# Rewrite of the helper that allocates and registers each phase's semaphores

A Trainium2 kernel in raw Bass, reviewed for correctness before it was run.

## The reference

~~~python
import numpy as np
import jax
import jax.numpy as jnp
def _softmax(x, axis=-1):
    return jax.nn.softmax(x, axis=axis)
def _gelu(x):
    return jax.nn.gelu(x, approximate=True)
def _silu(x):
    return jax.nn.silu(x)
def _sigmoid(x):
    return jax.nn.sigmoid(x)
def _layernorm(x, axis=-1, eps=1e-05):
    m = jnp.mean(x, axis=axis, keepdims=True)
    v = jnp.var(x, axis=axis, keepdims=True)
    return (x - m) / jnp.sqrt(v + eps)
def _scatter_add(tgt, idx, src, axis=0):
    return tgt.at[idx].add(src)
def _segment_sum(src, seg, n):
    return jax.ops.segment_sum(src, seg, n)
kernel_name = 'mk_gps_d1_gnn_r8_d0a8af'
def setup_inputs(seed: int=0):
    np.random.seed(seed)
    _w = jnp.asarray
    def _rec_inputs():
        import jax
        import jax.numpy as jnp
        _gk = jax.random.key(seed)
        x = -0.0003713 + 1 * jax.random.normal(jax.random.fold_in(_gk, 1), (6250, 256), jnp.float32)
        src = jax.random.randint(jax.random.fold_in(_gk, 2), (100000,), 0, 6250, jnp.int32)
        dst = jax.random.randint(jax.random.fold_in(_gk, 3), (100000,), 0, 6250, jnp.int32)
        _o = jnp.argsort(dst, stable=True)
        src = src[_o]
        dst = dst[_o]
        edge_attr_18 = 0.00023367 + 0.999922 * jax.random.normal(jax.random.fold_in(_gk, 11), (100000, 18), jnp.float32)
        return (x, src, dst, edge_attr_18)
    x, src, dst, edge_attr_18 = _rec_inputs()
    def _L0_gnn_setup():
        import jax, jax.numpy as jnp
        import numpy as np
        N, E = (6250, 100000)
        DIM, H, D = (256, 16, 8)
        DH = D * H
        IN_RPE = 18
        SCALE = D ** (-0.5)
        EPS = 1e-16
        def _segment_softmax(compat, s, num_nodes):
            m = jax.ops.segment_max(compat, s, num_segments=num_nodes)
            ex = jnp.exp(compat - m[s])
            den = jax.ops.segment_sum(ex, s, num_segments=num_nodes)
            return ex / (den[s] + EPS)
        key = jax.random.key(seed)
        ks = jax.random.split(key, 10)
        x = jax.random.normal(ks[0], (N, DIM), dtype=jnp.float32)
        edge_index = jax.random.randint(ks[1], (2, E), 0, N, dtype=jnp.int64)
        edge_attr = jax.random.normal(ks[2], (E, IN_RPE), dtype=jnp.float32)
        Wqkv = jax.random.normal(ks[3], (DIM, 2 * DH + DIM), dtype=jnp.float32) * DIM ** (-0.5)
        bqkv = jnp.zeros((2 * DH + DIM,), dtype=jnp.float32)
        Wk_rpe = jax.random.normal(ks[4], (IN_RPE, DH), dtype=jnp.float32) * IN_RPE ** (-0.5)
        bk_rpe = jnp.zeros((DH,), dtype=jnp.float32)
        Wq_rpe = jax.random.normal(ks[5], (IN_RPE, DH), dtype=jnp.float32) * IN_RPE ** (-0.5)
        bq_rpe = jnp.zeros((DH,), dtype=jnp.float32)
        return {'x': x, 'edge_index': edge_index, 'edge_attr': edge_attr, 'Wqkv': Wqkv, 'bqkv': bqkv, 'Wk_rpe': Wk_rpe, 'bk_rpe': bk_rpe, 'Wq_rpe': Wq_rpe, 'bq_rpe': bq_rpe}
    _L0_gnn_all = _L0_gnn_setup()
    _L0_gnn_in = {k: v for k, v in _L0_gnn_all.items() if k in ('Wqkv', 'bqkv', 'Wk_rpe', 'bk_rpe', 'Wq_rpe', 'bq_rpe')}
    del _L0_gnn_all
    def _L0_mix_setup():
        import jax, jax.numpy as jnp
        import numpy as np
        A, Bc, Cc = (0.5, 1.0, 1.0)
        H = 8
        EPS = 1e-12
        def _normalize(t):
            n = jnp.linalg.norm(t, axis=-1, keepdims=True)
            return t / jnp.maximum(n, EPS)
        key = jax.random.key(seed)
        ks = jax.random.split(key, 5)
        B, N, C = (8, 256, 256)
        D = C // H
        x = jax.random.normal(ks[0], (B, N, C), dtype=jnp.float32)
        Wqkv = jax.random.normal(ks[1], (3 * H * D, C), dtype=jnp.float32) * 0.02
        bqkv = jnp.zeros((3 * H * D,), dtype=jnp.float32)
        Wproj = jax.random.normal(ks[2], (C, H * D), dtype=jnp.float32) * 0.02
        bproj = jnp.zeros((C,), dtype=jnp.float32)
        temperature = jnp.ones((1, H, 1, 1), dtype=jnp.float32)
        return {'x': x, 'Wqkv': Wqkv, 'bqkv': bqkv, 'Wproj': Wproj, 'bproj': bproj, 'temperature': temperature}
    _L0_mix_all = _L0_mix_setup()
    _L0_mix_in = {k: v for k, v in _L0_mix_all.items() if k in ('Wqkv', 'bqkv', 'Wproj', 'bproj', 'temperature')}
    del _L0_mix_all
    def _L0_ffn_setup():
        import jax, jax.numpy as jnp
        import numpy as np
        BN_EPS = 0.001
        def _bn(h, g, b, m, v):
            return g * (h - m) * jax.lax.rsqrt(v + BN_EPS) + b
        key = jax.random.key(seed)
        ks = jax.random.split(key, 8)
        B, F, Df = (256, 64, 256)
        E, H, D = (8, 256, 256)
        s1 = 1.0 / np.sqrt(Df)
        s2 = 1.0 / np.sqrt(H)
        return {'x': jax.random.normal(ks[0], (B, F, Df), jnp.float32), 'Wr': jax.random.normal(ks[1], (Df, E), jnp.float32) * s1, 'br': jnp.zeros((E,), jnp.float32), 'W1': jax.random.normal(ks[2], (E, Df, H), jnp.float32) * s1, 'b1': jnp.zeros((E, H), jnp.float32), 'g1': jnp.ones((E, H), jnp.float32), 'be1': jnp.zeros((E, H), jnp.float32), 'm1': jnp.zeros((E, H), jnp.float32), 'v1': jnp.ones((E, H), jnp.float32), 'W2': jax.random.normal(ks[3], (E, H, H), jnp.float32) * s2, 'b2': jnp.zeros((E, H), jnp.float32), 'g2': jnp.ones((E, H), jnp.float32), 'be2': jnp.zeros((E, H), jnp.float32), 'm2': jnp.zeros((E, H), jnp.float32), 'v2': jnp.ones((E, H), jnp.float32), 'Wo': jax.random.normal(ks[4], (E, H, D), jnp.float32) * s2, 'bo': jnp.zeros((E, D), jnp.float32)}
    _L0_ffn_all = _L0_ffn_setup()
    _L0_ffn_in = {k: v for k, v in _L0_ffn_all.items() if k in ('Wr', 'br', 'W1', 'b1', 'g1', 'be1', 'm1', 'v1', 'W2', 'b2', 'g2', 'be2', 'm2', 'v2', 'Wo', 'bo')}
    del _L0_ffn_all
    return {'x': x, 'src': src, 'dst': dst, 'edge_attr_18': edge_attr_18, 'L0_gnn_Wqkv': _L0_gnn_in['Wqkv'], 'L0_gnn_bqkv': _L0_gnn_in['bqkv'], 'L0_gnn_Wk_rpe': _L0_gnn_in['Wk_rpe'], 'L0_gnn_bk_rpe': _L0_gnn_in['bk_rpe'], 'L0_gnn_Wq_rpe': _L0_gnn_in['Wq_rpe'], 'L0_gnn_bq_rpe': _L0_gnn_in['bq_rpe'], 'L0_mix_Wqkv': _L0_mix_in['Wqkv'], 'L0_mix_bqkv': _L0_mix_in['bqkv'], 'L0_mix_Wproj': _L0_mix_in['Wproj'], 'L0_mix_bproj': _L0_mix_in['bproj'], 'L0_mix_temperature': _L0_mix_in['temperature'], 'L0_ffn_Wr': _L0_ffn_in['Wr'], 'L0_ffn_br': _L0_ffn_in['br'], 'L0_ffn_W1': _L0_ffn_in['W1'], 'L0_ffn_b1': _L0_ffn_in['b1'], 'L0_ffn_g1': _L0_ffn_in['g1'], 'L0_ffn_be1': _L0_ffn_in['be1'], 'L0_ffn_m1': _L0_ffn_in['m1'], 'L0_ffn_v1': _L0_ffn_in['v1'], 'L0_ffn_W2': _L0_ffn_in['W2'], 'L0_ffn_b2': _L0_ffn_in['b2'], 'L0_ffn_g2': _L0_ffn_in['g2'], 'L0_ffn_be2': _L0_ffn_in['be2'], 'L0_ffn_m2': _L0_ffn_in['m2'], 'L0_ffn_v2': _L0_ffn_in['v2'], 'L0_ffn_Wo': _L0_ffn_in['Wo'], 'L0_ffn_bo': _L0_ffn_in['bo']}
def reference(x, src, dst, edge_attr_18, L0_gnn_Wqkv, L0_gnn_bqkv, L0_gnn_Wk_rpe, L0_gnn_bk_rpe, L0_gnn_Wq_rpe, L0_gnn_bq_rpe, L0_mix_Wqkv, L0_mix_bqkv, L0_mix_Wproj, L0_mix_bproj, L0_mix_temperature, L0_ffn_Wr, L0_ffn_br, L0_ffn_W1, L0_ffn_b1, L0_ffn_g1, L0_ffn_be1, L0_ffn_m1, L0_ffn_v1, L0_ffn_W2, L0_ffn_b2, L0_ffn_g2, L0_ffn_be2, L0_ffn_m2, L0_ffn_v2, L0_ffn_Wo, L0_ffn_bo):
    import jax
    import jax.numpy as jnp
    def _L0_gnn_ref(x, edge_index, edge_attr, Wqkv, bqkv, Wk_rpe, bk_rpe, Wq_rpe, bq_rpe):
        import jax, jax.numpy as jnp
        import numpy as np
        N, E = (6250, 100000)
        DIM, H, D = (256, 16, 8)
        DH = D * H
        IN_RPE = 18
        SCALE = D ** (-0.5)
        EPS = 1e-16
        def _segment_softmax(compat, s, num_nodes):
            m = jax.ops.segment_max(compat, s, num_segments=num_nodes)
            ex = jnp.exp(compat - m[s])
            den = jax.ops.segment_sum(ex, s, num_segments=num_nodes)
            return ex / (den[s] + EPS)
        n = x.shape[0]
        e = edge_index.shape[1]
        qkv = x @ Wqkv + bqkv
        q = qkv[:, :DH].reshape(n, H, D)
        k = qkv[:, DH:2 * DH].reshape(n, H, D)
        v = qkv[:, 2 * DH:].reshape(n, H, DIM // H)
        s, t = (edge_index[0], edge_index[1])
        qe = q[s] * SCALE
        ke = k[t]
        ke = ke + (edge_attr @ Wk_rpe + bk_rpe).reshape(e, H, D)
        qe = qe + (edge_attr @ Wq_rpe + bq_rpe).reshape(e, H, D)
        compat = jnp.einsum('ehd,ehd->eh', qe, ke)
        attn = _segment_softmax(compat, s, n)
        msg = (v[t] * attn[..., None]).reshape(e, DIM)
        out = jax.ops.segment_sum(msg, s, num_segments=n)
        return out
    def _L0_mix_ref(x, Wqkv, bqkv, Wproj, bproj, temperature):
        import jax, jax.numpy as jnp
        import numpy as np
        A, Bc, Cc = (0.5, 1.0, 1.0)
        H = 8
        EPS = 1e-12
        def _normalize(t):
            n = jnp.linalg.norm(t, axis=-1, keepdims=True)
            return t / jnp.maximum(n, EPS)
        B, N, C = x.shape
        D = C // H
        scale = float(D) ** 0.25
        qkv = (x @ Wqkv.T + bqkv).reshape(B, N, 3, H, D)
        qkv = jnp.transpose(qkv, (2, 0, 3, 1, 4))
        q, k, v = (qkv[0], qkv[1], qkv[2])
        q = q * scale
        v1 = jnp.concatenate([jnp.ones((B, H, N, 1), dtype=v.dtype), v], axis=-1)
        qn = _normalize(q) * (scale * temperature)
        kn = _normalize(k) * scale
        vN = v1 / N
        kv_mod = jnp.einsum('bhni,bhnj,bhne->bhije', kn, kn, vN)
        kv = jnp.einsum('bhnd,bhne->bhde', kn, vN)
        vsum = jnp.sum(vN, axis=-2)[:, :, None, :]
        y = A * jnp.einsum('bhni,bhnj,bhije->bhne', qn, qn, kv_mod) + scale ** 2 * Bc * jnp.einsum('bhnd,bhde->bhne', qn, kv) + scale ** 4 * Cc * vsum
        y_norm, y = (y[..., :1], y[..., 1:])
        y = y / y_norm
        out = jnp.transpose(y, (0, 2, 1, 3)).reshape(B, N, H * D)
        return out @ Wproj.T + bproj
    def _L0_ffn_ref(x, Wr, br, W1, b1, g1, be1, m1, v1, W2, b2, g2, be2, m2, v2, Wo, bo):
        import jax, jax.numpy as jnp
        import numpy as np
        BN_EPS = 0.001
        def _bn(h, g, b, m, v):
            return g * (h - m) * jax.lax.rsqrt(v + BN_EPS) + b
        feat = jnp.mean(x, axis=0)
        w = jax.nn.softmax(feat @ Wr + br, axis=-1)
        h = jnp.einsum('bfd,edh->bfeh', x, W1) + b1
        h = jax.nn.relu(_bn(h, g1, be1, m1, v1))
        h = jnp.einsum('bfeh,ehk->bfek', h, W2) + b2
        h = jax.nn.relu(_bn(h, g2, be2, m2, v2))
        y = jnp.einsum('bfeh,ehd->bfed', h, Wo) + bo
        return jnp.einsum('bfed,fe->bfd', y, w)
    edge_index = jnp.stack([src, dst])
    xn = _layernorm(x, axis=-1)
    x = x + _L0_gnn_ref(xn, edge_index, edge_attr_18, L0_gnn_Wqkv, L0_gnn_bqkv, L0_gnn_Wk_rpe, L0_gnn_bk_rpe, L0_gnn_Wq_rpe, L0_gnn_bq_rpe) + _L0_mix_ref(xn[None], L0_mix_Wqkv, L0_mix_bqkv, L0_mix_Wproj, L0_mix_bproj, L0_mix_temperature)[0]
    x = x + _L0_ffn_ref(_layernorm(x, axis=-1)[None], L0_ffn_Wr, L0_ffn_br, L0_ffn_W1, L0_ffn_b1, L0_ffn_g1, L0_ffn_be1, L0_ffn_m1, L0_ffn_v1, L0_ffn_W2, L0_ffn_b2, L0_ffn_g2, L0_ffn_be2, L0_ffn_m2, L0_ffn_v2, L0_ffn_Wo, L0_ffn_bo)[0]
    return x
_drawn_inputs = setup_inputs
def setup_inputs(seed=0):
    import zlib
    import numpy as np
    out = dict(_drawn_inputs(seed))
    spreads = {'L0_gnn_bqkv': (0.0, 0.1),
     'L0_gnn_bk_rpe': (0.0, 0.1),
     'L0_gnn_bq_rpe': (0.0, 0.1),
     'L0_mix_bqkv': (0.0, 0.344),
     'L0_mix_bproj': (0.0, 0.1),
     'L0_mix_temperature': (1.0, 0.6),
     'L0_ffn_br': (0.0, 0.304),
     'L0_ffn_b1': (0.0, 0.403),
     'L0_ffn_g1': (1.0, 0.2),
     'L0_ffn_be1': (0.0, 0.416),
     'L0_ffn_m1': (0.0, 0.404),
     'L0_ffn_v1': (1.0, 0.6),
     'L0_ffn_b2': (0.0, 0.289),
     'L0_ffn_g2': (1.0, 0.2),
     'L0_ffn_be2': (0.0, 0.303),
     'L0_ffn_m2': (0.0, 0.299),
     'L0_ffn_v2': (1.0, 0.6),
     'L0_ffn_bo': (0.0, 0.1)}
    factors = {'L0_mix_Wqkv': 37.023}
    for name, (base, spread) in spreads.items():
        noise = np.random.default_rng([zlib.crc32(name.encode()), seed]).standard_normal(out[name].shape)
        drawn = base * np.exp(spread * noise) if base else spread * noise
        out[name] = jnp.asarray(drawn.astype(out[name].dtype))
    for name, factor in factors.items():
        out[name] = (out[name] * factor).astype(out[name].dtype)
    return out
~~~

## The kernel before

This version passed the check below.

Parts that the change does not touch are left out, as marked.

~~~python
from contextlib import ExitStack
import numpy as np
import concourse.bass as bass
from concourse import mybir
F32 = mybir.dt.float32
BF16 = mybir.dt.bfloat16
I32 = mybir.dt.int32
ALU = mybir.AluOpType
ACT = mybir.ActivationFunctionType
AX = mybir.AxisListType.X
ENG = mybir.EngineType
P = 128
N, D = 6250, 256
NB = 50
NP = NB * P
HB = 49
E = 100000
ET = 784
EP = ET * P
FAKE = HB * P - 1
CH = 8
STEPS = 104
SLOTS = CH * STEPS * P
REC = 32
R_ONE, R_T, R_S, R_LO = 18, 19, 20, 21
GH, GD = 16, 8
MH, MD = 8, 32
ND = 17
PAIRS = ND * MD + MD + 1
NE = 8
CB = 5
NEG = -1.0e38
MSCALE = float(MD) ** 0.25
C_ID, C_IOTA, C_BEFORE, C_AFTER = 0, 128, 256, 384
C_SEL = 512
C_P = C_SEL + 7 * 128
C_MASK = C_P + 1
C_TILE = C_MASK + NB
C_END = C_TILE + CH * STEPS
def constants():
    c = np.zeros((P, C_END), np.float32)
    r = np.arange(P)
    c[:, C_ID:C_ID + P] = np.eye(P)
    c[:, C_IOTA:C_IOTA + P] = r[None, :]
    c[:, C_BEFORE:C_BEFORE + P] = r[None, :] < r[:, None]
    c[:, C_AFTER:C_AFTER + P] = r[:, None] < r[None, :]
    sel = c[:, C_SEL:C_SEL + 7 * P].reshape(P, 7, P)
    i = np.arange(MD)
    for part in range(3):
        for dd in range(4):
            sel[part * MD + i, 0, dd * MD + i] = 1
            for j in range(4):
                sel[part * MD + (i + 4 * j + dd) % MD, 1 + j, dd * MD + i] = 1
        sel[part * MD + i, 5, i] = 1
        sel[part * MD + (i + 16) % MD, 6, i] = 1
        sel[part * MD + i, 6, MD + i] = 1
    sel[96, 5, MD:2 * MD + 1] = 1
    sel[96, 6, 2 * MD] = 1
    c[:, C_P] = r
    node = np.arange(NP).reshape(NB, P).T
    c[:, C_MASK:C_MASK + NB] = (node < N) / np.float32(N)
    tile = np.arange(CH)[None, :] * STEPS + np.arange(STEPS)[:, None]
    c[:, C_TILE:C_END] = tile.reshape(-1)[None, :]
    return c
class Space:
    def __init__(self, arena, at, end):
        self.arena, self.at, self.end = arena, at, end
    def f32(self, *shape, dt=None):
        n = int(np.prod(shape))
        assert self.at + n <= self.end, (self.at, n, self.end)
        ap = self.arena[:, self.at:self.at + n]
        self.at += n
        if dt is not None:
            ap = ap.bitcast(dt)
        return split(ap, shape)
    def bf16(self, *shape):
        n = int(np.prod(shape))
        assert n % 2 == 0 and self.at + n // 2 <= self.end, (self.at, n, self.end)
        ap = self.arena[:, self.at:self.at + n // 2].bitcast(BF16)
        self.at += n // 2
        return split(ap, shape)
def split(ap, shape):
    if len(shape) == 1:
        return ap
    names = "abcd"[:len(shape)]
    return ap.rearrange(f"p ({' '.join(names)}) -> p {' '.join(names)}",
                        **{k: v for k, v in zip(names[1:], shape[1:])})
def over(ap, *dims):
    return bass.AP(tensor=ap.tensor, offset=ap.offset, ap=[list(ap.ap[0]), *[list(d) for d in dims]])
class Kernel:
    pass
def rounds(eng, n):
    yield 0
    with eng.Fori(1, n) as i:
        yield i
def need(eng, sem, value):
    if isinstance(value, int) and value <= 0:
        return
    eng.wait_ge(sem, value)
def sems(nc, k, phase, names):
    class Named:
        pass
    s = Named()
    for n in names.split():
        s.__dict__[n] = nc.alloc_semaphore(f"{phase}_{n}")
        k.sems.append(s.__dict__[n])
    return s
def phase_setup(nc, k):
    w = Space(k.arena, k.WORK0, k.COLS0)
    lin, scol_i, tcol_i, half = (w.f32(ET, dt=I32) for _ in range(4))
    slin = w.f32(ET)
    llin = w.bf16(ET)
    blank = w.f32(64, REC)
    with ExitStack() as ctx:
        s = sems(nc, k, "setup", "loaded low_row ints blanked stored consts")
        block = ctx.enter_context(nc.Block())
        @block.sync
        def _(sp):
            sp.dma_start(k.cst, k.consts).then_inc(s.consts, 16)
            sp.dma_start(lin, k.src_lin).then_inc(s.loaded, 16)
            sp.dma_start(scol_i, k.src_col).then_inc(s.loaded, 16)
            sp.dma_start(tcol_i, k.dst_col).then_inc(s.loaded, 16)
            sp.wait_ge(s.low_row, 2)
            sp.dma_start(k.row_s.rearrange("(p c) -> p c", p=P), slin).then_inc(s.stored, 16)
            sp.dma_start(k.row_lo.rearrange("(p c) -> p c", p=P), llin).then_inc(s.stored, 16)
            sp.wait_ge(s.blanked, 2)
            for n in range(SLOTS // (64 * P)):
                sp.dma_start(k.records[n * 64 * P:(n + 1) * 64 * P, :].rearrange("(p r) f -> p r f", p=P),
                             blank).then_inc(s.stored, 16)
            sp.wait_ge(s.stored, 16 * (2 + SLOTS // (64 * P)))
        @block.scalar
        def _(act):
            act.wait_ge(s.consts, 16)
            act.copy(k.ident_b, k.cst[:, C_ID:C_ID + P])
            act.copy(k.iota_b, k.cst[:, C_IOTA:C_IOTA + P])
            act.copy(k.sel_b, split(k.cst[:, C_SEL:C_SEL + 7 * P], (7, P)))
        @block.vector
        def _(dve):
            dve.memset(blank, 0.0).then_inc(s.blanked, 1)
            dve.wait_ge(s.blanked, 1)
            dve.memset(blank[:, :, R_S:R_S + 2], 300.0).then_inc(s.blanked, 1)
            dve.wait_ge(s.loaded, 48)
            dve.tensor_copy(slin, lin).then_inc(s.low_row, 1)
            dve.tensor_scalar(half, lin, 127, None, ALU.bitwise_and).then_inc(s.ints, 1)
            dve.wait_ge(s.ints, 1)
            dve.tensor_copy(llin, half).then_inc(s.low_row, 1)
            dve.tensor_copy(k.cols[:, 0], tcol_i)
            dve.tensor_copy(k.cols[:, 1], scol_i)
            dve.wait_ge(s.low_row, 2)
            dve.tensor_scalar(half, scol_i, 127, None, ALU.bitwise_and).then_inc(s.ints, 1)
            dve.wait_ge(s.ints, 2)
            dve.tensor_copy(k.cols[:, 2], half).then_inc(s.ints, 1)
            dve.wait_ge(s.ints, 3)
            dve.tensor_scalar(half, scol_i, 7, None, ALU.arith_shift_right).then_inc(s.ints, 1)
            dve.wait_ge(s.ints, 4)
            dve.tensor_copy(k.cols[:, 3], half)
def phase_nodes(nc, k):
    w = Space(k.arena, k.WORK0, k.COLS0)
    wg, wm = w.f32(2, 512), w.f32(2, 768)
    bias, ones, factor = w.f32(512 + 768), w.f32(P), w.f32(16)
    xb, xn, xT = w.f32(2, D), w.f32(2, D), w.f32(2, 2, P)
    stat, gnn = w.f32(2, 16), w.f32(2, 512)
    qs, rest = w.f32(2, P), w.f32(2, P)
    mix, sq = w.f32(2, 24, MD), w.f32(2, 16, MD)
    nrm = w.f32(2, 5, 16)
    kext, v1, qn, qrest = w.f32(2, MH, 48), w.f32(2, MH, 33), w.f32(2, MH, MD), w.f32(2, MH, MD)
    parts, qTs = w.bf16(2, MH, 98), w.bf16(2, MH, P)
    ps = k.ps
    with ExitStack() as ctx:
        s = sems(nc, k, "nodes", "passed weights set x_in0 x_in1 stats mean var root_v inv xn xT_ps xT proj gnn mixed "
                 "squared qpart v1 norm2 root_n clip recip factor normed split qT_ps qT "
                 "k_out0 k_out1 v_out0 v_out1 e_out0 e_out1 w_out0 w_out1 q_out0 q_out1")
        x_in, k_out, v_out, e_out, w_out, q_out = (
            (a, b) for a, b in ((s.x_in0, s.x_in1), (s.k_out0, s.k_out1), (s.v_out0, s.v_out1),
                                (s.e_out0, s.e_out1), (s.w_out0, s.w_out1), (s.q_out0, s.q_out1)))
        block = ctx.enter_context(nc.Block())
        @block.sync
        def _(sp):
            sp.dma_start(wg, k.gnn_w).then_inc(s.weights, 16)
            sp.dma_start(wm, k.mix_w).then_inc(s.weights, 16)
            sp.dma_start(bias[0:1, :], k.node_bias).then_inc(s.weights, 16)
            sp.dma_start(factor[:, 0:MH], k.temperature.to_broadcast([P, MH])).then_inc(s.weights, 16)
            for i in rounds(sp, NB // 2):
                for u in (0, 1):
                    b = 2 * i + u
                    need(sp, s.xn, b - 1)
                    sp.dma_start(xb[:, u, :], k.x[bass.ds(b * P, P), :]).then_inc(x_in[u], 16)
        @block.gpsimd
        def _(pool):
            for i in rounds(pool, NB // 2):
                for u in (0, 1):
                    b = 2 * i + u
                    pool.wait_ge(s.gnn, b + 1)
                    pool.dma_start(k.k_rows[bass.ds(b * P, P), :], gnn[:, u, P:2 * P]).then_inc(k_out[u], 16)
                    pool.dma_start(k.v_rows[bass.ds(b * P, P), :], gnn[:, u, 2 * P:]).then_inc(v_out[u], 16)
                    pool.wait_ge(s.v1, 2 * b + 2)
                    pool.dma_start(k.v1_rows[bass.ds(b * P, P), :],
                                   v1[:, u].rearrange("p h i -> p (h i)")).then_inc(w_out[u], 16)
                    pool.wait_ge(s.normed, 3 * b + 3)
                    pool.dma_start(k.kext_rows[bass.ds(b * P, P), :],
                                   kext[:, u].rearrange("p h i -> p (h i)")).then_inc(e_out[u], 16)
                    pool.wait_ge(s.qT, b + 1)
                    pool.dma_start(k.qT_rows[bass.ds(b * 97, 97), :],
                                   qTs[0:97, u].rearrange("p h i -> p (h i)")).then_inc(q_out[u], 16)
            for u in (0, 1):
                for sem in (k_out[u], v_out[u], w_out[u], e_out[u], q_out[u]):
                    pool.wait_ge(sem, 16 * (NB // 2))
        @block.tensor
        def _(pe):
            def queries_T(b, u):
                pe.wait_ge(s.split, 4 * b + 4)
                need(pe, s.qT, b)
                for h in range(MH):
                    mm = pe.transpose(k.ps_b[0:97, 4, h * P:(h + 1) * P], parts[:, u, h, 0:97], k.ident_b)
                mm.then_inc(s.qT_ps, 1)
            pe.wait_ge(s.weights, 64)
            pe.wait_ge(s.set, 1)
            for i in rounds(pe, NB // 2):
                for u in (0, 1):
                    b = 2 * i + u
                    pe.wait_ge(s.xn, b + 1)
                    need(pe, s.xT, b)
                    for c in range(2):
                        mm = pe.transpose(ps[:, 0, c * P:(c + 1) * P], xn[:, u, c * P:(c + 1) * P], k.ident)
                    mm.then_inc(s.xT_ps, 1)
                    pe.wait_ge(s.xT, b + 1)
                    need(pe, s.mixed, 3 * b)
                    for bank, wt, c0, n, at in ((1, wg, 0, 512, 0), (2, wm, 0, 512, 512), (3, wm, 512, 256, 1024)):
                        for c in range(2):
                            pe.matmul(ps[:, bank, 0:n], xT[:, u, c, :], wt[:, c, c0:c0 + n],
                                      start=(c == 0), stop=False)
                        mm = pe.matmul(ps[:, bank, 0:n], ones[0:1, :], bias[0:1, at:at + n],
                                       start=False, stop=True)
                    mm.then_inc(s.proj, 1)
                    if not (isinstance(b, int) and b == 0):
                        queries_T(b - 1, 1 - u)
            queries_T(NB - 1, 1)
        @block.scalar
        def _(act):
            def root_of_norms(b, u):
                act.wait_ge(s.norm2, b + 1)
                act.activation(nrm[:, u, 1], nrm[:, u, 0], ACT.Sqrt).then_inc(s.root_n, 1)
            def queries_T(b, u):
                act.wait_ge(s.qT_ps, b + 1)
                need(act, q_out[u], 16 * (b // 2) if isinstance(b, int) else 8 * (b - u))
                act.copy(qTs[0:97, u], split(k.ps_b[0:97, 4, :], (MH, P))).then_inc(s.qT, 1)
            for i in rounds(act, NB // 2):
                for u in (0, 1):
                    b = 2 * i + u
                    act.wait_ge(s.var, b + 1)
                    act.activation(stat[:, u, 9:10], stat[:, u, 8:9], ACT.Sqrt).then_inc(s.root_v, 1)
                    act.wait_ge(s.xT_ps, b + 1)
                    act.copy(xT[:, u], split(ps[:, 0, 0:2 * P], (2, P))).then_inc(s.xT, 1)
                    if not (isinstance(b, int) and b == 0):
                        root_of_norms(b - 1, 1 - u)
                    act.wait_ge(s.proj, b + 1)
                    need(act, k_out[u], 16 * i)
                    need(act, v_out[u], 16 * i)
                    need(act, s.split, 4 * b - 4)
                    act.copy(gnn[:, u, :], ps[:, 1, :]).then_inc(s.gnn, 1)
                    act.activation(mix[:, u, 0:8], split(ps[:, 2, 0:D], (8, MD)), ACT.Copy,
                                   scale=MSCALE).then_inc(s.mixed, 1)
                    act.copy(mix[:, u, 8:16], split(ps[:, 2, D:], (8, MD))).then_inc(s.mixed, 1)
                    act.copy(mix[:, u, 16:24], split(ps[:, 3, 0:D], (8, MD))).then_inc(s.mixed, 1)
                    act.wait_ge(s.mixed, 3 * b + 3)
                    act.activation(sq[:, u], mix[:, u, 0:16], ACT.Square).then_inc(s.squared, 1)
                    if not (isinstance(b, int) and b == 0):
                        queries_T(b - 1, 1 - u)
            root_of_norms(NB - 1, 1)
            queries_T(NB - 1, 1)
        @block.vector
        def _(dve):
            def layer_norm(b, u, i):
                dve.wait_ge(x_in[u], 16 * (i + 1))
                need(dve, s.xT_ps, b - 1)
                dve.bn_stats(stat[:, u, 0:6], xb[:, u, :]).then_inc(s.stats, 1)
                dve.wait_ge(s.stats, b + 1)
                dve.sem_inc(s.passed)
                dve.bn_aggr(stat[:, u, 6:8], stat[:, u, 0:6]).then_inc(s.mean, 1)
                dve.wait_ge(s.mean, b + 1)
                dve.tensor_scalar(stat[:, u, 8:9], stat[:, u, 7:8], 1e-5, None, ALU.add).then_inc(s.var, 1)
                dve.wait_ge(s.root_v, b + 1)
                dve.reciprocal(stat[:, u, 10:11], stat[:, u, 9:10]).then_inc(s.inv, 1)
                dve.wait_ge(s.inv, b + 1)
                dve.tensor_scalar(xn[:, u, :], xb[:, u, :], stat[:, u, 6:7], stat[:, u, 10:11],
                                  ALU.subtract, ALU.mult).then_inc(s.xn, 1)
            def attention_inputs(b, u):
                i = b // 2 if isinstance(b, int) else None
                first = isinstance(b, int) and b < 2
                q = k.qtab[:, bass.ds(b, 1)].rearrange("p o t d -> p (o t) d")
                dve.wait_ge(s.gnn, b + 1)
                dve.tensor_scalar(qs[:, u, :], gnn[:, u, 0:P], GD ** -0.5, None, ALU.mult).then_inc(s.qpart, 1)
                dve.wait_ge(s.mixed, 3 * b + 3)
                if not first:
                    dve.wait_ge(w_out[u], 8 * (b - u))
                mask = k.cst[:, bass.ds(C_MASK + b, 1)]
                dve.tensor_scalar(v1[:, u, :, 1:33], mix[:, u, 16:24], mask, None, ALU.mult).then_inc(s.v1, 1)
                dve.tensor_scalar(v1[:, u, :, 0:1], split(ones[:, 0:MH], (MH, 1)), mask, None,
                                  ALU.mult).then_inc(s.v1, 1)
                dve.wait_ge(s.qpart, 5 * b + 1)
                dve.tensor_copy(q[:, 0], qs[:, u, :]).then_inc(s.qpart, 1)
                dve.wait_ge(s.squared, b + 1)
                dve.tensor_reduce(nrm[:, u, 0], sq[:, u], AX, ALU.add).then_inc(s.norm2, 1)
                dve.wait_ge(s.qpart, 5 * b + 2)
                dve.tensor_tensor(rest[:, u, :], qs[:, u, :], q[:, 0], ALU.subtract).then_inc(s.qpart, 1)
                dve.wait_ge(s.root_n, b + 1)
                dve.tensor_scalar(nrm[:, u, 2], nrm[:, u, 1], 1e-12, None, ALU.max).then_inc(s.clip, 1)
# ... lines 308 to 349 left out
def phase_kv_sums(nc, k):
# ... lines 351 to 356 left out
    with ExitStack() as ctx:
        s = sems(nc, k, "kv", "set in0 in1 pairs lin used summed copied turned")
        arrived = (s.in0, s.in1)
        block = ctx.enter_context(nc.Block())
# ... lines 361 to 436 left out
def phase_mix_out(nc, k):
# ... lines 438 to 444 left out
    with ExitStack() as ctx:
        s = sems(nc, k, "mix", "weights set q_in0 q_in1 x_in0 x_in1 a_ps a4_ps b_ps a_sb a4_sb qq y recip yo yT_ps "
                 "yT proj xo out0 out1")
        q_in, x_in, out = (s.q_in0, s.q_in1), (s.x_in0, s.x_in1), (s.out0, s.out1)
# ... lines 449 to 585 left out
def phase_histogram(nc, k):
    w = Space(k.arena, k.WORK0, k.COLS0)
    low, high, zero = w.bf16(2, 8, P), w.bf16(2, 8, NB), w.bf16(P)
    with ExitStack() as ctx:
        s = sems(nc, k, "hist", "set hot used")
        block = ctx.enter_context(nc.Block())
        @block.vector
# ... lines 593 to 618 left out
def phase_starts(nc, k):
# ... lines 620 to 626 left out
    with ExitStack() as ctx:
        s = sems(nc, k, "starts", "set sums turned col after blocks d")
        block = ctx.enter_context(nc.Block())
        @block.tensor
# ... lines 631 to 669 left out
def phase_scatter(nc, k):
# ... lines 671 to 678 left out
    with ExitStack() as ctx:
        s = sems(nc, k, "scatter", "passed set rows0 rows1 attr0 attr1 low_T hot fields seeded count table looked summed "
                 "ranked slots out0 out1")
        rows, attr, out = (s.rows0, s.rows1), (s.attr0, s.attr1), (s.out0, s.out1)
# ... lines 683 to 775 left out
def records_of(k, g):
    return k.records.rearrange("(c g e) f -> g e c f", c=CH, g=STEPS)[bass.ds(g, 1)].rearrange(
        "o e c f -> (o e) c f")
def blocks_of(nc, k, g, engine):
    return nc.values_load_multi_w_load_instructions(
        k.blocks[0:1, bass.ds(g * CH, CH)], engines=[engine], min_val=0, max_val=HB - 1,
        skip_runtime_bounds_check_because="phase_starts keeps them at most HB - 1")[1]
def phase_compat(nc, k):
# ... lines 784 to 792 left out
    with ExitStack() as ctx:
        s = sems(nc, k, "compat", "passed weights r_in0 r_in1 t k_in0 k_in1 hot hot_ps hot_T rec_ps rec_T qk ks prod score "
                 "node turned stored")
        r_in, k_in = (s.r_in0, s.r_in1), (s.k_in0, s.k_in1)
# ... lines 797 to 925 left out
def phase_seg_max(nc, k):
    L = STEPS * P
# ... lines 928 to 931 left out
    with ExitStack() as ctx:
        s = sems(nc, k, "segmax", "d ends turned carry back")
        block = ctx.enter_context(nc.Block())
        @block.tensor
# ... lines 936 to 988 left out
def phase_messages(nc, k):
# ... lines 990 to 994 left out
    with ExitStack() as ctx:
        s = sems(nc, k, "msg", "passed cleared r_in0 r_in1 t v_in0 v_in1 ex ex_ps weight hot msg sums acc")
        r_in, v_in = (s.r_in0, s.r_in1), (s.v_in0, s.v_in1)
        block = ctx.enter_context(nc.Block())
# ... lines 999 to 1085 left out
def phase_norm2(nc, k):
# ... lines 1087 to 1092 left out
    with ExitStack() as ctx:
        s = sems(nc, k, "norm2", "passed weights set x_in0 x_in1 den inv_den g1 x1 stats mean var root inv xn xT_ps xT "
                 "logit_ps logit out0 out1 d e")
        x_in, out = (s.x_in0, s.x_in1), (s.out0, s.out1)
# ... lines 1097 to 1179 left out
def phase_route(nc, k):
# ... lines 1181 to 1185 left out
    with ExitStack() as ctx:
        s = sems(nc, k, "route", "turned low ex d turn_w wT bn root bn_in")
        block = ctx.enter_context(nc.Block())
        @block.sync
# ... lines 1190 to 1245 left out
def phase_experts(nc, k):
# ... lines 1247 to 1252 left out
    HALF = CB * P // 2
    ps = k.ps
    ROUNDS = NB // CB
    with ExitStack() as ctx:
        s = sems(nc, k, "experts", "weights x_in h_ps h y_ps y out gate seed_ps seed")
        block = ctx.enter_context(nc.Block())
        @block.sync
# ... lines 1260 to 1344 left out
def build(nc, x, src_lin, src_col, dst_col, attr, consts, gnn_w, mix_w, node_bias, temperature, proj_w, proj_bias,
          rpe_w, route_w, route_bias, w1, w2, w3, out_bias, bn, out, upto=99, probes=None):
    k = Kernel()
    for name, ap in dict(x=x, src_lin=src_lin, src_col=src_col, dst_col=dst_col, attr=attr, consts=consts,
                         gnn_w=gnn_w, mix_w=mix_w, node_bias=node_bias, temperature=temperature, proj_w=proj_w,
                         proj_bias=proj_bias, rpe_w=rpe_w, route_w=route_w, route_bias=route_bias, w1=w1, w2=w2,
                         w3=w3, out_bias=out_bias, bn=bn, out=out).items():
        k.__dict__[name] = ap
    scratch = lambda n, shape, dt=F32: nc.dram_tensor(n, shape, dt).ap()
    k.row_s, k.row_lo = scratch("row_s", [EP]), scratch("row_lo", [EP], BF16)
# ... lines 1355 to 1359 left out
    with ExitStack() as ctx:
        q_words, breaks_words, score_words, acc_words = NB * 3 * P // 2, STEPS * P // 2 + 16, STEPS * P, NB * (D + GH)
        total = 53200
        arena = ctx.enter_context(nc.sbuf_tensor("arena", [P, total], F32))
        k.arena = arena
        k.sems = []
        c = Space(arena, 0, total)
        k.cst = c.f32(C_END + C_END % 2)[:, 0:C_END]
# ... lines 1368 to 1392 left out
        psum = ctx.enter_context(nc.psum_tensor("banks", [P, 8, 512], F32))
        k.ps = psum[:, :, :]
        k.ps_b = psum[:, :, :].rearrange("p b w -> p (b w)").bitcast(BF16).rearrange("p (b w) -> p b w", b=8)
        phases = [phase_setup, phase_nodes, phase_kv_sums, phase_mix_out, phase_histogram, phase_starts,
                  phase_scatter, phase_compat, phase_seg_max, phase_messages, phase_norm2, phase_route,
                  phase_experts]
        for n, phase in enumerate(phases[:upto]):
            phase(nc, k)
            if phase is phase_scatter or n == len(phases) - 1:
                nc.clear_and_free_semaphores(k.sems)
                nc.all_engine_barrier()
                k.sems = []
        if probes:
            probes(nc, k)
def layout(inputs):
# ... lines 1408 to 1436 left out
    for layer in ("1", "2"):
        for n in ("b", "g", "be", "m", "v"):
            r[f"bn_{n}{layer}"] = units(a[f"L0_ffn_{n}{layer}"])
    return {n: np.ascontiguousarray(v) for n, v in r.items()}
def kernel(**inputs):
    import concourse.bacc as bacc
    from concourse.bass_utils import run_bass_kernel_spmd
    arrays = layout(inputs)
    nc = bacc.Bacc("TRN2", target_bir_lowering=False, num_devices=1)
    args = {n: nc.dram_tensor(f"in_{n}", v.shape, mybir.dt.from_np(v.dtype), kind="ExternalInput").ap()
            for n, v in arrays.items()}
    out = nc.dram_tensor("out", [NP, D], F32, kind="ExternalOutput").ap()
    bn = [args.pop(n) for n in list(args) if n.startswith("bn_")]
    build(nc, **args, bn=bn, out=out)
    result = run_bass_kernel_spmd(nc, [{f"in_{n}": v for n, v in arrays.items()}], core_ids=[0])
    return result.results[0]["out"][:N]
~~~

## The change

The helper `sems` gives every phase an object with one semaphore per name and records all of them in `k.sems`, so that `build` can clear and free them together. The rewrite builds the name-to-semaphore mapping in one dict comprehension, appends the mapping's values to `k.sems`, and returns a `SimpleNamespace` in place of a locally defined class. Callers keep using attributes such as `s.loaded` and `s.x_in0`. The emitted program is meant to stay the same.

~~~diff
--- before.py
+++ after.py
@@ -1,5 +1,6 @@
 from contextlib import ExitStack
+from types import SimpleNamespace
 import numpy as np
 import concourse.bass as bass
 from concourse import mybir
 F32 = mybir.dt.float32
@@ -97,15 +98,11 @@
     if isinstance(value, int) and value <= 0:
         return
     eng.wait_ge(sem, value)
 def sems(nc, k, phase, names):
-    class Named:
-        pass
-    s = Named()
-    for n in names.split():
-        s.__dict__[n] = nc.alloc_semaphore(f"{phase}_{n}")
-        k.sems.append(s.__dict__[n])
-    return s
+    named = {n: nc.alloc_semaphore(f"{phase}_{n}") for n in names.split()}
+    k.sems += named.values()
+    return SimpleNamespace(**named)
 def phase_setup(nc, k):
     w = Space(k.arena, k.WORK0, k.COLS0)
     lin, scol_i, tcol_i, half = (w.f32(ET, dt=I32) for _ in range(4))
     slin = w.f32(ET)
~~~

## The check

The check is the build for the chip, then a run in the instruction-level simulator with its race detector on. The run must end, and the outputs must be finite and agree with the reference within bounds. The ways it can end:

A. it passes
B. a data race: two accesses to the same memory (SBUF, PSUM or DRAM) that nothing orders, a PSUM bank conflict among them
C. a semaphore race: a wait that different increments can meet, or an increment or clear that is not ordered with a wait and can change what the wait sees
D. deadlock or hang: instructions wait on each other for ever, whether the build finds the cycle, the simulator stops, or the run times out
E. NaN or inf turns up in an output or on the way
F. wrong values: finite, but they differ from the reference by more than the check allows
G. a read of memory that was never written or still holds another tile's data, or an access out of bounds
H. the build refuses the kernel: no space, an operand or instruction that the hardware rules do not allow, or a check of the builder such as low-precision accumulation
I. the chip stops the program with an error

## The review, before the run

The change touches only `sems` and one import. No engine instruction, wait value, buffer or access pattern is edited. The risk is therefore that the helper yields different semaphores, a different order, or an incomplete list for clearing.

**Duplicate names.** This is the one real difference in which handles the two helpers record. The old loop appended every allocation to `k.sems`. The new line `named = {n: nc.alloc_semaphore(f"{phase}_{n}") for n in names.split()}` would allocate twice for a repeated name but keep only the last, so the first would never be cleared or freed. All thirteen name strings are visible and none repeats a name:
- Up to scatter the counts are setup 6, nodes 38, kv 9, mix 21, hist 3, starts 7 and scatter 18, which makes 102.
- After scatter they are compat 19, segmax 5, msg 14, norm2 23, route 9 and experts 10, which makes 80.
- The look-alikes `x_in0`/`x_in1`, `hot`/`hot_ps`/`hot_T`, `ex`/`ex_ps` and `qT`/`qT_ps` are distinct strings.
- Adjacent string literals join with a trailing space (`"... gnn mixed "` then `"squared ..."`), so no names fuse.

Both groups stay below the 256 hardware semaphores on the core that the Trainium skill's overview page gives, of which some are reserved, and neither number moves.

**Allocation order.** A comprehension evaluates its value expressions in the order of `names.split()`, and a dict keeps insertion order. Semaphores are therefore allocated as before and `named.values()` lists them as before. `nc` and `phase` are ordinary closure names there.

**Registration.** `k.sems += named.values()` extends the list in place and rebinds the attribute on `k`. List `+=` accepts any iterable, so a dict view works, and it copies the handles rather than holding the view. `k.sems` starts as `[]` and is reset to `[]` after each clear, so `nc.clear_and_free_semaphores(k.sems)` still receives a list of handles. The clears remain after `phase_scatter` and after the last phase, each followed by `nc.all_engine_barrier()`.

**Attribute access.** `SimpleNamespace(**named)` needs string keys, which they are. None is `self` or a dunder. `set` is only an attribute here and does not shadow the builtin. No Python keyword is used as a name: `in0` and `in1` are legal identifiers. A `SimpleNamespace` has a writable `__dict__`, so later attribute assignment in the omitted code would still work. It is unhashable, unlike an instance of the old class, but the visible phases use `s` only for attribute lookup; tuples such as `x_in` hold the handles.

**Import.** `from types import SimpleNamespace` is standard library, and no visible code rebinds either name.

**Counts, spot-checked on unchanged code.**
- Setup: three loads give `s.loaded` 48, which matches `dve.wait_ge(s.loaded, 48)`.
- Setup: `low_row` is incremented by `slin` and `llin`, matching the wait for 2.
- Setup: the `s.stored` wait is `16 * (2 + SLOTS // (64 * P))`, which is the two row stores plus 13 blank stores. SLOTS is 8·104·128 = 106496, divided by 8192.
- Nodes: `x_in[u]` gains 16 per trip against `16 * (i + 1)`. Each output semaphore ends at 16·25, as `16 * (NB // 2)` demands.
- Nodes: four weight DMAs give 64 against `pe.wait_ge(s.weights, 64)`.

**Memory and numerics.** The arena offsets, PSUM banks, dtypes and arithmetic are untouched, so the previous version's pass carries over.

The place that deserves the least trust is the dict's collapse of repeated names, and the full name lists close it. The remainder is the omitted code using `s` in some way other than by attribute, for example as a hash key, which is unlikely.

A 96%, B 0.5%, C 1%, D 0.5%, E 0.2%, F 0.4%, G 0.2%, H 1%, I 0.2%.

Forecast: A.

## The result

The version passed the check.

## Which parts matter

Each of these was run through the same check:

- the change without its part at lines 101 to 107 (from `class Named:`) of the kernel before: passed the check

## Why

The edit changes how Python handles for semaphores are collected. It emits no instruction and alters no wait value, so the question is whether `sems` still allocates the same semaphores in the same order, registers all of them, and exposes them under the same names.

**Allocation.** The old loop called `nc.alloc_semaphore(f"{phase}_{n}")` once per word of `names.split()`. The comprehension `named = {n: nc.alloc_semaphore(f"{phase}_{n}") for n in names.split()}` makes the same calls in the same order. Dict and list differ only for a repeated name: the second handle replaces the first in `named`, while the old loop put both in `k.sems`. The thirteen name strings are printed in full, and none repeats a word. They give 102 semaphores up to `phase_scatter` and 80 after it, as before.

A repeat would have left its first handle out of `k.sems`, so `nc.clear_and_free_semaphores(k.sems)` would neither clear nor free it. What the check would have made of that is not run.

**Registration.** `k.sems += named.values()` extends the list that `build` creates with `k.sems = []`, so the handles of several phases gather until the clear. Three small slips stand close to this line, and none was run.
- `k.sems = named.values()` would keep only the newest phase's handles, and the clear after `phase_scatter` would cover that phase alone.
- `k.sems += named` would append the names, since iterating a dict gives its keys, and strings would reach the clear.
- `k.sems.append(named.values())` would nest a view inside the list.

**Attribute access.** `SimpleNamespace(**named)` turns each key into an attribute. `s.x_in0`, `s.set` and `s.low_row` resolve to the handles they named before. All keys are strings and legal identifiers, and none is a Python keyword, so the dotted uses parse as before.

**Import.** `from types import SimpleNamespace` supplies the one new name. Without it, the first call of `sems`, in `phase_setup`, would raise a `NameError` before any phase was built. That is not run.

**What the runs say.** The full change passed. The change without its part at lines 101 to 107 also passed; that version has the old helper beside an import it does not use. The import is therefore harmless alone, and the helper passes in either form. Together with the earlier pass, this fits a rewrite that leaves the program the same.

**What stays open.** The emitted instruction streams are not printed side by side, so their identity rests on reading the helper. Most phase bodies are left out, and a use of `s` other than by attribute could sit there. The pass shows that no such use stops the build or spoils this run. No run shows how the check would react to a lost or doubled handle.

## On a chip

By reading the code, the change alters no instruction, wait or buffer, so it raises no question for a chip that the earlier version did not raise already. The Trainium skill's page "ScalarE: Activation LUTs" says that the hardware evaluates a piecewise cubic, that the square-root table is generated to a loose error budget, and that the error should be measured. No chip run is shown.

## The review in hindsight

The forecast was right. The deciding step was to name the one difference in which handles the two helpers record, the dict's collapse of a repeated name, and then to close it by reading every printed name string for repeats. The review also counted the names: 102 semaphores before the first clear and 80 after it. Those counts hold on recount.

The second useful step was to check that list `+=` accepts a dict view and copies its elements, so that `k.sems` is still a list of handles when it is cleared.

The remaining doubt, an unusual use of `s` in omitted code, was stated openly and given little weight. The passing run is consistent with that. The spot checks of unchanged wait counts were correct but could not have decided the outcome, since the edit reaches none of them.

## What to carry to other kernels

When a helper that allocates resources is rewritten, compare allocation order, the number of handles registered for release, and the way callers reach them. A dict keyed by name, in place of a loop with `append`, drops a handle when a name repeats, so read every name list that is passed in. When accumulation into a shared list is rewritten, check that it still extends the list with the handles themselves and does not replace the list or add the keys.
